# A change to a kernel

A Trainium2 kernel in raw Bass. Each change is traced through the code before it is run; then its result is given, and at the end why.

## The inputs

The reference program's inputs, by name, type and shape:

~~~text
L0_attn_x: float32 [16, 1024, 256]
L0_attn_log_A: float32 [256, 32]
L0_attn_B_w: float32 [32, 256]
L0_attn_B_b: float32 [32]
L0_attn_C_w: float32 [32, 256]
L0_attn_C_b: float32 [32]
L0_attn_D_skip: float32 [256]
L0_attn_dt_w: float32 [256, 256]
L0_attn_dt_b: float32 [256]
L0_ffn_wg: float32 [256, 8]
L0_ffn_w1: float32 [8, 256, 1024]
L0_ffn_b1: float32 [8, 1024]
L0_ffn_w2: float32 [8, 1024, 256]
L0_ffn_b2: float32 [8, 256]
~~~

## The kernel

This version passes the check below. Parts that the changes do not touch are left out, as marked.

~~~python
from contextlib import ExitStack
import concourse.bass as bass
from concourse import mybir
ALU = mybir.AluOpType
ACT = mybir.ActivationFunctionType
AX = mybir.AxisListType.X
F32 = mybir.dt.float32
BF16 = mybir.dt.bfloat16
I32 = mybir.dt.int32
P = 128
EPS = 1e-5
def ssm_moe(nc, x, log_a, bc_wt, bc_b, d_skip, dt_wt, dt_b, wg, w1, b1_t, w2, b2,
            ident_d, upper_d, emin_d, iota_d, tokval_d, rsum_d, out):
    B, S, D = x.shape
    T = B * S
    N = log_a.shape[1] // 2
    R = 4
    RD = P // R
    NJ = N // R
    NQ = D // RD
    E, _, H = w1.shape
    CAP = 2 * T // E
    NT = T // P
    KD = D // P
    HALF = S // 2
    TB = HALF // P
    NG = 8
    HPB = N // NG
    STEPS = B * 2 * HPB
    SPE = STEPS // E
    SPS = 2 * HPB
    JPS = 2
    GPP = NQ // 2
    G = 4
    U = 4
    NGRP = NT // G
    HC = H // P
    SL = 2 * T // STEPS
    SJ = SL // P
    Q = S // NG
    LPE = CAP // P
    ROT = 2
    BIG = float(1 << 20)
    xf = x.rearrange("b s d -> (b s) d")
    outf = out.rearrange("b s d -> (b s) d")
    xn_d = nc.dram_tensor("xn_rows", [T, D + 2], F32, kind="Internal").ap()
    xnt_d = nc.dram_tensor("xn_transposed", [KD, P, T], F32, kind="Internal").ap()
    bc_d = nc.dram_tensor("bc_rows", [4 * 2 * N, S], F32, kind="Internal").ap()
    dt_d = nc.dram_tensor("dt_rows", [2 * D, S], F32, kind="Internal").ap()
    dtx_d = nc.dram_tensor("dtx_rows", [2 * D, S], F32, kind="Internal").ap()
    def groups(a):
        return a.rearrange("(i j p) d -> i p j d", p=P, j=G)
    with ExitStack() as ctx:
        def sb(name, shape, dt=F32):
            return ctx.enter_context(nc.sbuf_tensor(name, shape, dt))
        def sem(name):
            return ctx.enter_context(nc.semaphore(name))
        bank = ctx.enter_context(nc.psum_tensor("bank", [P, 8, 512], F32))
        ident = sb("ident", [P, P])
        upper = sb("upper", [P, P])
        ones = sb("ones", [P, P])
        emin = sb("emin", [P, E])
        iota = sb("iota", [P, E * LPE])
        tokval = sb("tokval", [P, 1])
        iota_pair = sb("iota_pair", [P, E * LPE, 2], BF16)
        col_h = sb("col_h", [P, 2 * NT], BF16)
        prt_h = sb("prt_h", [P, 2 * NT], BF16)
        num_h = sb("num_h", [P, 2 * NT], BF16)
        rsum = sb("rsum", [P, RD])
        dskip_m = sb("dskip_m", [P, KD, P])
        dskip = sb("dskip", [P, KD])
        wg_sb = sb("wg_sb", [P, KD, E])
        a_neg = sb("a_neg", [P, KD * N])
        dtw = sb("dtw", [P, KD, D])
        dtb = sb("dtb", [P, KD])
        bcw = sb("bcw", [P, KD, 2 * N])
        bcb = sb("bcb", [2 * N, 1])
        b1_sb = sb("b1_sb", [P, (E + 1) * HC])
        b2_row = sb("b2_row", [1, (E + 1) * D])
        w1_sb = sb("w1_sb", [P, KD, H])
        w2_sb = sb("w2_sb", [P, HC, D])
        HR = NG
        h = sb("h", [P, HR, S])
        bstat = sb("bstat", [P, G, 6])
        mv = sb("mv", [P, 2, G, 2])
        rstd = sb("rstd", [P, 2, G])
        eps_c = sb("eps_c", [P, 1])
        b_sb = sb("b_sb", [P, 2, S])
        c_sb = sb("c_sb", [P, 2, S])
        dt = sb("dt", [P, GPP, S])
        dtx = sb("dtx", [P, GPP, S])
        xt_in = dt[:].rearrange("p a t -> p (a t)").rearrange("p (a j d) -> p a j d", a=U, d=D)
        xn = h[:, 0:GPP].rearrange("p a t -> p (a t)").rearrange("p (a j d) -> p a j d", a=U, d=D)
        logit, pos, oh0, oh1 = (dtx[:, i, :].rearrange("p (i e) -> p i e", e=E) for i in range(4))
        oh = [oh0, oh1]
        HB = 4
# ... lines 97 to 103 left out
        OHB = 8
        oh_c = hc[:, 4:8].bitcast(BF16).rearrange("p a t -> p (a t)").rearrange("p (s i c r) -> p s i c r", s=2, c=E * LPE, r=2)
        gates = sb("gates", [P, NT, 2])
        UB = 4
# ... lines 108 to 117 left out
        dt_n = sb("dt_n", [P, KD, Q])
        dtx_n = sb("dtx_n", [P, KD, Q])
        xnt_out = b_sb[:].rearrange("p a (k t) -> p a k t", k=KD)
        y_t = sb("y_t", [P, 2, HALF])
        y_sb = sb("y_sb", [P, 2 * TB, D])
        zv = sb("zv", [P, KD, Q])
        za = sb("za", [P, KD, Q])
        ze = sb("ze", [P, KD, Q])
        bcv = sb("bcv", [2 * N, Q])
        gidx = sb("gidx", [P, SJ], I32)
        sidx = sb("sidx", [P, SJ], I32)
        xg = sb("xg", [P, 2, SJ, D + 2])
        gate2 = sb("gate2", [P, SJ])
        gate = sb("gate", [P, SJ])
        xgt = sb("xgt", [P, KD, SL])
        ht = sb("ht", [P, HC, SL])
        o_sb = sb("o_sb", [P, 2, SJ, D])
        y_ps = bank[:, 0:2, :]
        a_ps = [bank[:, 2 + 2 * i:4 + 2 * i, :].rearrange("p b c -> p (b c)") for i in range(2)]
        c_ps = bank[:, 6, :]
        m_ps = bank[:, 7, :].rearrange("p (c s) -> p c s", s=SL)
        map_ps = bank[:, 4, :]
        map_low, map_high = map_ps[:, 0:E * LPE], map_ps[:, E * LPE:2 * E * LPE]
        z_ps = bank[:, 6, 0:KD * Q]
        bc_ps = bank[0:2 * N, 6, KD * Q:(KD + 1) * Q]
        zl_ps = bank[:, 6, KD * Q:2 * KD * Q].rearrange("p (k t) -> p k t", k=KD)
        turn_ps = bank[:, 6, :].rearrange("p (k s) -> p k s", s=SL)
        waits_passed = sem("waits_passed")
        consts_in = sem("consts_in")
        weights_in = sem("weights_in")
        x_in = [sem(f"x_in{i}") for i in range(U)]
        stats_done = sem("stats_done")
        aggr_done = sem("aggr_done")
        std_done = sem("std_done")
        rstd_done = sem("rstd_done")
        xn_done = sem("xn_done")
        xn_out = [sem(f"xn_out{i}") for i in range(U)]
        xnt_st = [sem(f"xnt_st{i}") for i in range(2)]
        base_out = sem("base_out")
        sk_used = sem("sk_used")
        turned = sem("turned")
        xnt_done = sem("xnt_done")
        lt_done = sem("lt_done")
        lt_copied = sem("lt_copied")
        logits_done = sem("logits_done")
        dve_seq = sem("dve_seq")
        zeroed = sem("zeroed")
        pe_route = sem("pe_route")
# ... lines 166 to 198 left out
        scan_done = sem("scan_done")
        hc_done = sem("hc_done")
        nsum_done = sem("nsum_done")
        gate_mul = sem("gate_mul")
# ... lines 203 to 206 left out
        y_out = sem("y_out")
        prep_filled = sem("prep_filled")
        bcv_done = sem("bcv_done")
        v_done = sem("v_done")
        za_done = sem("za_done")
        ze_done = sem("ze_done")
        l_done = sem("l_done")
        dt_done = sem("dt_done")
        prep_done = sem("prep_done")
        FD = HC // 2
        FS = FD + SJ
        TURNED0, XNT0, LT0, LOGITS0, SCAN0, NSUM0 = U, 2, 2, 2, UB, 2
        NBASE = B
        OHQ = 2 * NT // OHB // NG
        OHP = OHB // 2
        def settle(eng):
            eng.sem_inc(waits_passed, 1)
        def start_at_one(eng, *sems):
            for s in sems:
                eng.sem_inc(s, 1)
        block = ctx.enter_context(nc.Block())
        @block.sync
        def _(sp):
            start_at_one(sp, *xn_out, b_st, dt_st, dtx_st)
            x_g, xn_g = groups(xf), groups(xn_d[:, 0:D])
            def load_x(par, grp):
                sp.dma_start(xt_in[:, par], x_g[bass.ds(grp, 1)].rearrange("a p j d -> (a p) j d")).then_inc(x_in[par], 16)
            for r in range(U):
                load_x(r, r)
            for dst, src in ((ident, ident_d), (upper, upper_d), (emin, emin_d), (iota, iota_d),
                             (tokval, tokval_d), (rsum, rsum_d), (dskip, d_skip),
                             (wg_sb, wg.rearrange("(k p) e -> p k e", p=P))):
                sp.dma_start(dst[:], src).then_inc(consts_in, 16)
            for dst, src in ((a_neg[:], log_a), (dtw[:], dt_wt.rearrange("(k p) e -> p k e", p=P)), (dtb[:], dt_b),
                             (bcw[:], bc_wt.rearrange("(k p) e -> p k e", p=P)), (bcb[:], bc_b),
                             (b1_sb[:, 0:E * HC], b1_t), (b1_sb[:, E * HC:(E + 1) * HC], b1_t[:, 0:HC]),
                             (b2_row[:, 0:E * D], b2.partition_broadcast(1)),
                             (b2_row[:, E * D:(E + 1) * D], b2[0:D].partition_broadcast(1))):
                sp.dma_start(dst, src).then_inc(weights_in, 16)
            def rows_out(grp, r):
                sp.wait_ge(xn_done, grp + 2)
                sp.dma_start(xn_g[bass.ds(grp, 1)].rearrange("a p j d -> (a p) j d"),
                             xn[:, r]).then_inc(xn_out[r], 16)
            with sp.Fori(0, NGRP // U - 1) as ii:
                for r in range(U):
                    rows_out(ii * U + r, r)
                    load_x(r, ii * U + r + U)
            for r in range(U):
                rows_out(NGRP - U + r, r)
                if r == 0:
                    load_x(0, 0)
            for r in range(2):
                sp.wait_ge(xnt_st[r], 16 * (NGRP // 2) + 1)
            for r in range(U):
                sp.wait_ge(xn_out[r], 16 * (NGRP // U) + 1)
                sp.wait_ge(x_in[r], 16 * (NGRP // U + (r == 0)))
            def load_xnt(par, b):
                src = xnt_d.rearrange("k p t -> p k t")[:, :, bass.ds(b * S, S)]
                sp.dma_start(xnt[:, par], src).then_inc(xnt_in, 16)
            def load_w1(e):
                src = w1[bass.ds(e, 1)].rearrange("a (k p) h -> p (a k) h", p=P)
                sp.dma_start(w1_sb[:], src).then_inc(w1_in, 16)
            def load_w2(e):
                src = w2[bass.ds(e, 1)].rearrange("a (c p) d -> p (a c) d", p=P)
                sp.dma_start(w2_sb[:], src).then_inc(w2_in, 16)
            def load_bc(dst, sem_in, row, jj):
                first = jj // (2 * NG) % 4 * 2 * N + row + jj % NG * R
                src = bc_d[bass.ds(first, R), :].unsqueeze(0).to_broadcast([RD, R, S])
                sp.dma_start(dst, src).then_inc(sem_in, 16)
            def load_b(buf, jj):
                load_bc(b_sb[:, buf, :], b_in[buf], N, jj)
            def load_c(buf, jj):
                load_bc(c_sb[:, buf, :], c_in[buf], 0, jj)
            def load_group(dst, src_d, sem_in, par, gh, gp):
                src = src_d[(par * NQ + gh * GPP + gp) * RD:(par * NQ + gh * GPP + gp + 1) * RD, :]
                sp.dma_start(dst[:, gp, :], src.unsqueeze(1).to_broadcast([RD, R, S])).then_inc(sem_in, 16)
            def load_dt(par, gh, gp):
                load_group(dt, dt_d, dt_in[gp], par, gh, gp)
            def load_dtx(par, gh, gp):
                load_group(dtx, dtx_d, dtx_in[gp], par, gh, gp)
            def store_bc(p, slot, q):
                sp.dma_start(bc_d[bass.ds(slot * 2 * N, 2 * N), bass.ds(q * Q, Q)], bcv[:]).then_inc(b_st, 16)
            def rows_of(t, par, q):
                return t[bass.ds(par * D, D), bass.ds(q * Q, Q)].rearrange("(k p) t -> p k t", p=P)
            def store_dt(p, par, q):
                sp.wait_ge(dt_done, p + 2)
                settle(sp)
                sp.dma_start(rows_of(dt_d, par, q), dt_n[:]).then_inc(dt_st, 16)
            def store_dtx(p, par, q):
                sp.wait_ge(prep_done, p + 2)
                settle(sp)
                sp.dma_start(rows_of(dtx_d, par, q), dtx_n[:]).then_inc(dtx_st, 16)
            load_xnt(0, 0)
            load_xnt(1, 1)
            rows = T // NBASE
            for i in range(NBASE):
                sp.dma_start(outf[i * rows:(i + 1) * rows].rearrange("(p r) d -> p (r d)", p=P),
                             xf[i * rows:(i + 1) * rows].rearrange("(p r) d -> p (r d)", p=P)).then_inc(base_out, 16)
            load_w1(0)
            load_w2(0)
            with sp.Fori(0, NG) as q:
                sp.wait_ge(bcv_done, q + 1)
                settle(sp)
                store_bc(q, 0, q)
                store_dt(q, 0, q)
                store_dtx(q, 0, q)
            sp.wait_ge(bcv_done, NG + 1)
            store_bc(NG, 1, 0)
            store_dt(NG, 1, 0)
            store_dtx(NG, 1, 0)
            sp.wait_ge(bcv_done, NG + 2)
            store_bc(NG + 1, 1, 1)
            sp.wait_ge(base_out, 16 * NBASE)
            sp.wait_ge(xnt_in, 32)
            sp.wait_ge(b_st, 16 * (NG + 2) + 1)
            sp.wait_ge(dt_st, 16 * (NG + 1) + 1)
            sp.wait_ge(dtx_st, 16 * (NG + 1) + 1)
# ... lines 324 to 333 left out
            with sp.Fori(0, E) as e:
                for s in range(SPE):
# ... lines 336 to 342 left out
                    def next_dtx(gp):
                        sp.wait_ge(u_ready, st * NG + 4 + gp + 2)
                        settle(sp)
                        sp.wait_ge(dtx_st, 16 * NG * (b + gh + 1) + 1)
                        settle(sp)
                        load_dtx(npar, ngh, gp)
                    def next_dt(gp):
                        sp.wait_ge(a_ready, st * NG + 4 + gp + 2)
                        settle(sp)
                        sp.wait_ge(dt_st, 16 * NG * (b + gh + 1) + 1)
                        settle(sp)
                        load_dt(npar, ngh, gp)
                    def next_b(j):
                        sp.wait_ge(u_ready, st * NG + 4 * j + 3 + 2)
                        settle(sp)
                        sp.wait_ge(b_st, 16 * NG * (b + (2 if s % SPS == SPS - 1 else 1)) + 1)
                        settle(sp)
                        load_b(j, 2 * st + 2 + j)
                    def next_c(j):
                        sp.wait_ge(c_ready, 4 * st + (1 if j == 1 else 3) + 2)
                        settle(sp)
                        load_c(j, 2 * st + 2 - j)
                    last = ng == HPB - 1
                    if ng == 1:
# ... lines 367 to 369 left out
                        settle(sp)
                        src = xnt_d.rearrange("k p t -> p k t")[:, gh, bass.ds((b + 2) % B * S, S)]
                        sp.dma_start(xnt[:, bo, gh, :], src).then_inc(xnt_in, 16)
                    next_b(0)
                    if last:
# ... lines 375 to 394 left out
                    next_c(0)
                    sp.wait_ge(bcv_done, NG + 2 + st + 1)
                    settle(sp)
                    store_bc(NG + 2 + st, seq2 % 4, q2)
# ... lines 399 to 419 left out
        def _(pe):
            def turn(dst, src, start):
                return pe.matmul(dst, src, ident[:], start=start, stop=True, is_transpose=True, skip_group_check=True)
            pe.sem_inc(turned, TURNED0)
            pe.sem_inc(logits_done, LOGITS0)
# ... lines 425 to 427 left out
            def turn_group(grp, r):
                pe.wait_ge(xn_done, grp + 2)
                pe.wait_ge(xnt_done, grp - 1 + XNT0)
                for k in range(KD):
                    for j in range(G):
                        mm = turn(bank[:, 2 * (r % 2) + k, j * P:(j + 1) * P], xn[:, r % U, j, k * P:(k + 1) * P], True)
                mm.then_inc(turned, 1)
            def logits_group(grp, r):
                pe.wait_ge(xnt_done, grp + 1 + XNT0)
                for k in range(KD):
                    mm = pe.matmul(bank[0:E, 6 + r % 2, :], wg_sb[:, k, :], xnt_out[:, r % 2, k, :],
                                   start=(k == 0), stop=(k == KD - 1))
                mm.then_inc(lt_done, 1)
            def turn_logits(grp, r):
                pe.wait_ge(lt_copied, grp + 1)
                for j in range(G):
                    mm = pe.matmul(lg_ps[:, bass.ds((grp * G + j) * E, E)], lt_sb[:, r % 2, j * P:(j + 1) * P],
                                   ident[0:E, 0:E], start=True, stop=True)
                mm.then_inc(logits_done, 1)
# ... lines 447 to 452 left out
            for r in range(U):
                logits_group(NGRP - U + r, r)
                if r < U - 1:
                    turn_group(NGRP - U + r + 1, r + 1)
                turn_logits(NGRP - U + r, r)
            def prep_z(par, q):
                for g in range(KD):
                    for k in range(KD):
                        src = xnt[:, bass.ds(par, 1), k, bass.ds(q * Q, Q)].rearrange("p a t -> p (a t)")
                        mm = pe.matmul(z_ps[:, g * Q:(g + 1) * Q], dtw[:, k, g * P:(g + 1) * P], src,
                                       start=(k == 0), stop=(k == KD - 1))
                return mm
            def prep_bc(par, q):
                for k in range(KD):
                    src = xnt[:, bass.ds(par, 1), k, bass.ds(q * Q, Q)].rearrange("p a t -> p (a t)")
                    mm = pe.matmul(bc_ps, bcw[:, k, :], src, start=(k == 0), stop=(k == KD - 1))
                return mm
            def prep(p, par, q):
                pe.wait_ge(dt_done, p + 1)
                prep_z(par, q)
                prep_bc(par, q).then_inc(prep_filled, 1)
            def count(k):
                pe.wait_ge(gate_in, k + 1)
                ohf = oh[k].rearrange("p i e -> p (i e)")
                for c in range(2):
                    pe.matmul(bank[:, c, :], upper[:], ohf[:, c * 512:(c + 1) * 512], start=True, stop=True)
                    mm = pe.matmul(bank[:, 2 + c, :], ones[:], ohf[:, c * 512:(c + 1) * 512], start=True, stop=True)
                mm.then_inc(pe_route, 1)
            for k in range(2):
                count(k)
                if k == 0:
                    pe.wait_ge(gate_out, 1)
            pe.wait_ge(map_cleared, 1)
            pe.wait_ge(weights_in, 16 * 9)
            pe.wait_ge(xnt_in, 32)
            with pe.Fori(0, NG) as q:
                prep(q, 0, q)
                for o in range(OHQ):
                    n = q * OHQ + o
                    pe.wait_ge(oh_ready, n + 1)
                    pe.wait_ge(low_ready, n + 1)
                    for r in range(OHB):
                        i, k = r // 2, r % 2
                        pe.matmul(map_low, oh_low[:, o % 2, i, :, k], oh_c[:, o % 2, i, :, k],
                                  start=False, stop=True, skip_group_check=True)
                        mm = pe.matmul(map_high, oh_high[:, o % 2, i, :, k], oh_c[:, o % 2, i, :, k],
                                       start=False, stop=True, skip_group_check=True)
                    mm.then_inc(oh_used, 1)
            def turn_slots(buf):
                for kk in range(KD):
                    for j in range(SJ):
                        mm = turn(turn_ps[:, kk, j * P:(j + 1) * P], xg[:, buf, j, kk * P:(kk + 1) * P], True)
                mm.then_inc(xgt_filled, 1)
            def sum_states(th):
                for c in range(GPP):
                    mm = pe.matmul(y_ps[c * RD:(c + 1) * RD, th, :], rsum[:], hc[:, GPP * th + c, :],
                                   start=False, stop=True, skip_group_check=True, tile_position=(0, c * RD))
                mm.then_inc(nsum_done, 1)
            def turn_y(th):
                for tb in range(TB):
                    mm = turn(y_ps[:, th, tb * P:(tb + 1) * P], y_t[:, th, tb * P:(tb + 1) * P], True)
                mm.then_inc(yt_turned, 1)
            def add_skip(par, gh, th):
                pe.matmul(y_ps[:, th, :], dskip_m[:, gh, :],
                          xnt[:, bass.ds(par, 1), gh, th * HALF:(th + 1) * HALF].rearrange("p a t -> p (a t)"),
                          start=True, stop=True, skip_group_check=True).then_inc(sk_used, 1)
            for p in (NG, NG + 1):
# ... lines 520 to 524 left out
            with pe.Fori(0, E) as e:
                for st_e in range(SPE):
# ... lines 527 to 529 left out
                    hf = 2 * b + gh
                    ex = e + st_e // (SPE - ROT)
                    def free(f):
                        pe.wait_ge(evac_done, st * FS + f + 1)
                        settle(pe)
                    def moe_up(f):
                        if f == 0:
                            pe.wait_ge(w1_in, 16 * (ex + 1))
                            pe.wait_ge(xgt_done, st + 1)
                        free(f)
                        for c in range(2):
                            ch = 2 * f + c
                            for kk in range(KD):
                                mm = pe.matmul(m_ps[:, c, :], w1_sb[:, kk, ch * P:(ch + 1) * P], xgt[:, kk, :],
                                               start=(kk == 0), stop=(kk == KD - 1))
                        mm.then_inc(fill_done, 1)
                    def moe_down(j):
                        if j == 0:
                            pe.wait_ge(w2_in, 16 * (ex + 1))
                        free(FD + j)
                        for c in range(HC):
                            pe.matmul(m_ps[:, j, :], ht[:, c, j * P:(j + 1) * P], w2_sb[:, c, :],
                                      start=(c == 0), stop=False)
                        pe.matmul(m_ps[:, j, :], ones[0:1, :], b2_row[:, bass.ds(ex * D, D)],
                                  start=False, stop=True).then_inc(fill_done, 1)
                    def quad(i):
                        pe.wait_ge(hc_done, st * 4 + i + 2)
                        sum_states(i % 2)
                    def prepare():
                        par, q = (b + 1 + (s + 2) // NG) % 2, (s + 2) % NG
                        pe.wait_ge(xnt_in, 16 * (hf + 2 + ng // 2))
                        pe.wait_ge(hc_done, st * 4 + 3)
                        settle(pe)
                        prep_z(par, q)
                        prep_bc(par, q).then_inc(prep_filled, 1)
                    def y_turned(th):
                        pe.wait_ge(yt_ready, 2 * hf + th + 1)
                        turn_y(th)
                    def skip(th):
                        pe.wait_ge(y_evac, 2 * hf + th + 2)
                        settle(pe)
                        add_skip(b % 2, gh, th)
                    moe_up(0)
                    moe_up(1)
                    quad(0)
                    moe_up(2)
                    if ng == 0:
                        y_turned(0)
                    prepare()
                    moe_up(3)
                    if ng == 0:
                        skip(0)
                    quad(1)
                    pe.wait_ge(xg_in, 16 * SJ * (st + 2))
                    pe.wait_ge(hc_done, st * 4 + 4)
                    turn_slots((s + 1) % 2)
                    if ng == 0:
                        y_turned(1)
                    moe_down(0)
                    quad(2)
                    if ng == 0:
                        skip(1)
                    moe_down(1)
                    quad(3)
            for th in range(2):
                pe.wait_ge(hc_done, STEPS * 4 + th + 2)
                sum_states(th)
                pe.wait_ge(yt_ready, 2 * 2 * B + th + 1)
                turn_y(th)
        @block.scalar
        def _(act):
# ... lines 601 to 604 left out
            def std(par):
                return act.activation(rstd[:, par, :], mv[:, par, :, 1], ACT.Sqrt, bias=eps_c[:, 0:1])
            xnt_g = xnt_d.rearrange("k p (i t) -> i p k t", t=G * P)
            std(0).then_inc(std_done, 1)
            with act.Fori(0, NGRP // U) as ii:
                for r in range(U):
                    grp = ii * U + r
                    act.wait_ge(aggr_done, grp + 2)
                    act.wait_ge(xn_done, grp + 1)
                    std((r + 1) % 2).then_inc(std_done, 1)
                    act.wait_ge(turned, grp + 1 + TURNED0)
                    act.wait_ge(xnt_st[r % 2], 16 * (ii * (U // 2) + r // 2) + 1)
                    act.wait_ge(lt_done, grp - 1 + LT0)
                    act.activation(xnt_out[:, r % 2].rearrange("p k t -> p (k t)"),
                                   bank[:, 2 * (r % 2):2 * (r % 2) + 2, :].rearrange("p b c -> p (b c)"),
                                   ACT.Copy).then_inc(xnt_done, 1)
                    act.wait_ge(xnt_done, grp + 1 + XNT0)
                    act.dma_start(xnt_g[bass.ds(grp, 1)].rearrange("a p k t -> (a p) k t"),
                                  xnt_out[:, r % 2]).then_inc(xnt_st[r % 2], 16)
                    act.wait_ge(lt_done, grp + 1 + LT0)
                    act.wait_ge(logits_done, grp - 1 + LOGITS0)
                    settle(act)
                    act.activation(lt_sb[:, r % 2, :], bank[0:E, 6 + r % 2, :], ACT.Copy).then_inc(lt_copied, 1)
            act.preload_act_table_set("natural_log_exp_and_others")
            act.wait_ge(weights_in, 16 * 9)
            act.activation(a_neg[:], a_neg[:], ACT.Exp).then_inc(setup_act, 1)
            act.wait_ge(setup_act, 1)
            act.mul(a_neg[:], a_neg[:], -1.0).then_inc(setup_act, 1)
            act.wait_ge(gate_in, 3)
            act.activation(e2, e2, ACT.Exp).then_inc(setup_act, 1)
            act.wait_ge(setup_act, 3)
            act.wait_ge(gates_ready, 1)
            act.dma_start(xn_d[:, D:D + 2].rearrange("(i p) d -> p i d", p=P), gates[:]).then_inc(gates_out, 16)
            def evac_z(p):
                act.wait_ge(dt_done, p + 1)
                for g in range(KD):
                    ins = act.activation(zv[:, g, :], z_ps[:, g * Q:(g + 1) * Q], ACT.Identity, bias=dtb[:, g:g + 1])
                return ins
            def evac_bc(p):
                act.wait_ge(b_st, 16 * p + 1)
                return act.activation(bcv[:], bc_ps, ACT.Identity, bias=bcb[:, 0:1])
            def evac_prep(p):
                act.wait_ge(prep_filled, p + 1)
                evac_z(p).then_inc(v_done, 1)
                evac_bc(p).then_inc(bcv_done, 1)
            def softplus(p):
                act.activation(za[:], zv[:], ACT.Abs).then_inc(za_done, 1)
                act.wait_ge(za_done, p + 1)
                act.activation(ze[:], za[:], ACT.Exp, scale=-1.0).then_inc(ze_done, 1)
            def log_part(p):
                act.wait_ge(ze_done, p + 1)
                act.activation(zl_ps, ze[:], ACT.Ln, bias=1.0).then_inc(l_done, 1)
            def low_part(n, buf):
                act.wait_ge(ohp_done, n + 1)
                act.activation(oh_low[:, buf].rearrange("p i c r -> p (i c r)"),
                               oh_p[:, buf].rearrange("p i c r -> p (i c r)"), ACT.Copy,
                               scale=tokval[:, 0:1]).then_inc(low_ready, 1)
            with act.Fori(0, NG) as q:
                for o in range(OHQ):
                    low_part(q * OHQ + o, o % 2)
                    if o == 0:
                        evac_prep(q)
                        act.wait_ge(v_done, q + 1)
                    if o == 1:
                        softplus(q)
                    if o == 2:
                        log_part(q)
            for p in (NG, NG + 1):
                evac_prep(p)
                act.wait_ge(v_done, p + 1)
                softplus(p)
                log_part(p)
            def decay(k, col):
                act.activation(a_ps[k % 2], dt[:, k % GPP, :], ACT.Exp, scale=a_neg[:, col:col + 1]).then_inc(a_ready, 1)
            def slots_in(turned):
                act.wait_ge(xgt_filled, turned)
                act.activation(xgt[:], turn_ps, ACT.Copy).then_inc(xgt_done, 1)
                act.wait_ge(xgt_done, turned)
            def y_down(th, value):
                act.wait_ge(nsum_done, value)
                act.activation(y_t[:, th, :], y_ps[:, th, :], ACT.Copy).then_inc(yt_ready, 1)
            def y_up(th, gh, turned):
                act.wait_ge(yt_turned, turned)
                act.activation(y_sb[:, th * TB:(th + 1) * TB, gh * P:(gh + 1) * P],
                               y_ps[:, th, :].rearrange("p (j d) -> p j d", d=P), ACT.Copy).then_inc(y_evac, 1)
# ... lines 690 to 697 left out
            with act.Fori(0, E) as e:
                for st_e in range(SPE):
                    b, s = e * (SPE // SPS) + st_e // SPS, st_e % SPS
                    st = b * SPS + s
                    gh, ng = s // HPB, s % HPB
                    hf = 2 * b + gh
                    p = NG + 2 + st
                    ex = e + st_e // (SPE - ROT)
                    def filled(f):
                        act.wait_ge(fill_done, st * FS + f + 1)
                        settle(act)
                    def up_out(f):
                        filled(f)
                        for c in range(2):
                            ch = 2 * f + c
                            ins = act.activation(ht[:, ch, :], m_ps[:, c, :], ACT.Relu,
                                                 bias=b1_sb[:, bass.ds(ex * HC + ch, 1)])
                        ins.then_inc(evac_done, 1)
                    def prep_out():
                        act.wait_ge(prep_filled, p + 1)
                        evac_z(p).then_inc(v_done, 1)
                        evac_bc(p).then_inc(bcv_done, 1)
                        act.wait_ge(bcv_done, p + 1)
                    def down_out(j):
                        if j == 0:
                            act.wait_ge(o_scattered, 16 * SJ * (st + 1))
                            act.wait_ge(gate_ready, st + 2)
                        filled(FD + j)
                        act.activation(o_sb[:, s % 2, j, :], m_ps[:, j, :], ACT.Copy,
                                       scale=gate[:, j:j + 1]).then_inc(evac_done, 1)
                    def c_copy(i):
                        if i == 0:
                            act.wait_ge(c_in[1], 16 * (st + 2))
                            act.wait_ge(dt_done, p + 2)
                        else:
                            if i == 2:
                                act.wait_ge(c_in[0], 16 * (st + 1))
                            act.wait_ge(hc_done, 4 * st + i + 1)
                        j, th = (0 if i in (2, 3) else 1), i % 2
                        act.activation(c_ps, c_sb[:, j, th * HALF:(th + 1) * HALF], ACT.Copy).then_inc(c_ready, 1)
                    def gates_in():
                        act.wait_ge(xg_in, 16 * SJ * (st + 1))
                        settle(act)
                        for j in range(SJ):
                            ins = act.activation(gate2[:, j:j + 1], xg[:, s % 2, j, D + 1:D + 2], ACT.Copy,
                                                 scale=slot_k[:, bass.ds((st + ROT) * SJ + j, 1), 1])
                        ins.then_inc(gate_mul, 1)
                        act.wait_ge(gate_mul, st + 1)
                        settle(act)
                        for j in range(SJ):
                            ins = act.activation(gate[:, j:j + 1], xg[:, s % 2, j, D:D + 1], ACT.Identity,
                                                 scale=slot_k[:, bass.ds((st + ROT) * SJ + j, 1), 0], bias=gate2[:, j:j + 1])
                        ins.then_inc(gate_ready, 1)
                    def lay_gather():
                        act.wait_ge(xg_in, 16 * SJ * (st + 2))
                        settle(act)
                        act.activation(gidx[:], slot_tok[:, bass.ds((st + ROT + 2) * SJ + SJ, SJ)], ACT.Copy).then_inc(gidx_done, 1)
                    def lay_scatter():
                        act.wait_ge(o_scattered, 16 * SJ * (st + 2))
                        settle(act)
                        act.activation(sidx[:], slot_dst[:, bass.ds((st + ROT + 1) * SJ, SJ)], ACT.Copy).then_inc(sidx_done, 1)
                    for k in range(NG):
                        tk, ts = (k + 2) % NG, s + (k + 2) // NG
                        tng, tgh = ts % HPB, ts // HPB % 2
                        if k == 3:
                            prep_out()
                            c_copy(2)
                        if tng == 0 and tk < GPP:
                            act.wait_ge(dt_in[tk], 16 * (2 * b + ts // HPB + 1))
                        act.wait_ge(scan_done, st * NG + k + 1 + SCAN0)
                        decay(tk, (JPS * tng + tk // GPP) * NQ + tgh * GPP + tk % GPP)
                        if k == 0:
                            up_out(0)
                            c_copy(1)
                            gates_in()
                        if k == 1:
                            up_out(1)
                            if ng == 0:
                                y_down(0, 4 * st + 1 + NSUM0)
                        if k == 2:
                            up_out(2)
                            if ng == 0:
                                if gh == 1:
                                    act.wait_ge(y_out, 16 * 2 * (b + 1))
                                y_up(0, 1 - gh, 2 * hf + 1)
                            lay_gather()
                        if k == 4:
                            up_out(3)
                            if ng == 0:
                                y_down(1, 4 * st + 2 + NSUM0)
                            slots_in(st + 2)
                            act.wait_ge(v_done, p + 1)
                            softplus(p)
                            c_copy(3)
# ... lines 792 to 794 left out
                        if k == 6:
                            down_out(0)
                            act.wait_ge(hc_done, 4 * st + 5)
                            log_part(p)
                        if k == 7:
                            c_copy(0)
                            down_out(1)
                            lay_scatter()
            act.wait_ge(hc_done, 4 * STEPS + 2)
            act.activation(c_ps, c_sb[:, 1, HALF:S], ACT.Copy).then_inc(c_ready, 1)
            act.wait_ge(y_out, 16 * 2 * B)
            for th in range(2):
                y_down(th, 4 * STEPS + th + 1 + NSUM0)
                y_up(th, 1, 2 * 2 * B + th + 1)
        @block.gpsimd
        def _(pool):
            start_at_one(pool, u_ready, prep_done)
            pool.memset(o_sb[:], 0.0).then_inc(zeroed, 1)
            pool.memset(y_sb[:], 0.0).then_inc(zeroed, 1)
            def dtx_part(p, par, q):
                pool.wait_ge(dt_done, p + 2)
                pool.wait_ge(dtx_st, 16 * p + 1)
                settle(pool)
                pool.tensor_tensor(dtx_n[:], dt_n[:],
                                   xnt[:, bass.ds(par, 1), :, bass.ds(q * Q, Q)].rearrange("p a k t -> p (a k) t"),
                                   ALU.mult).then_inc(prep_done, 1)
            with pool.Fori(0, NG) as q:
                dtx_part(q, 0, q)
            dtx_part(NG, 1, 0)
            def gather(nx, buf, j):
                if j == 0:
                    pool.wait_ge(gidx_done, nx + 1)
                    pool.wait_ge(gate_ready, nx)
                    settle(pool)
                rows = bass.IndirectOffsetOnAxis(ap=gidx[:, j:j + 1], axis=0)
                pool.indirect_dma_start(xg[:, buf, j, :], None, xn_d, rows,
                                        bounds_check=T - 1, oob_is_err=False).then_inc(xg_in, 16)
            def scatter(st, buf, j, added):
                if j == 0:
                    pool.wait_ge(sidx_done, st + 1)
                    pool.wait_ge(evac_done, st * FS + 1)
                    if added is not None:
                        pool.wait_ge(y_out, 16 * added)
                    settle(pool)
                rows = bass.IndirectOffsetOnAxis(ap=sidx[:, j:j + 1], axis=0)
                pool.indirect_dma_start(outf, rows, o_sb[:, buf, j, :], None, bounds_check=T - 1, oob_is_err=False,
                                        compute_op=ALU.add).then_inc(o_scattered, 16)
            def add_y(hf, th):
                pool.dma_start(groups(outf)[bass.ds(hf, 1)].rearrange("a p j d -> (a p) j d"),
                               y_sb[:, th * TB:(th + 1) * TB, :], accum_op=ALU.add).then_inc(y_out, 16)
            pool.wait_ge(gates_out, 16)
# ... lines 846 to 848 left out
            for j in range(SJ):
                rows = bass.IndirectOffsetOnAxis(ap=gidx[:, j:j + 1], axis=0)
                pool.indirect_dma_start(xg[:, 0, j, :], None, xn_d, rows,
                                        bounds_check=T - 1, oob_is_err=False).then_inc(xg_in, 16)
# ... lines 853 to 859 left out
            for j in range(SJ):
                rows = bass.IndirectOffsetOnAxis(ap=sidx[:, j:j + 1], axis=0)
                pool.indirect_dma_start(outf, rows, o_sb[:, 1, j, :], None, bounds_check=T - 1, oob_is_err=False,
                                        compute_op=ALU.add).then_inc(o_scattered, 16)
# ... lines 864 to 898 left out
        def _(dve):
            start_at_one(dve, xn_done, hc_done, dt_done)
            seq = [0]
            def link(ins):
                seq[0] += 1
                ins.then_inc(dve_seq, 1)
                dve.wait_ge(dve_seq, seq[0])
            dve.memset(eps_c[:], EPS)
            dve.memset(ones[:], 1.0)
            dve.memset(slot_dst[:], 2 * T)
            dve.memset(slot_tok[:], 0).then_inc(setup_dve, 1)
            dve.wait_ge(setup_dve, 1)
            def stats(par):
                for j in range(G):
                    ins = dve.bn_stats(bstat[:, j, :], xt_in[:, par, j, :])
                return ins
            def aggr(par):
                for j in range(G):
                    ins = dve.bn_aggr(mv[:, par, j, :], bstat[:, j, :])
                return ins
# ... lines 919 to 922 left out
            with dve.Fori(0, NGRP // U) as ii:
                for r in range(U):
# ... lines 925 to 938 left out
                    for j in range(G):
                        ins = dve.tensor_scalar(xn[:, r, j, :], xt_in[:, r, j, :], mv[:, s2, j, 0:1],
                                                rstd[:, s2, j:j + 1], ALU.subtract, ALU.mult)
                    ins.then_inc(xn_done, 1)
            dve.wait_ge(logits_done, NGRP + LOGITS0)
# ... lines 944 to 952 left out
            for k in range(2):
# ... lines 954 to 961 left out
                dve.sem_inc(gate_in, 1)
            dve.tensor_tensor(e2, mx[1], mx[0], ALU.subtract).then_inc(gate_in, 1)
            def prep_dt(p):
                dve.wait_ge(l_done, p + 1)
                dve.wait_ge(dt_st, 16 * p + 1)
                dve.wait_ge(prep_done, p + 1)
                dve.scalar_tensor_tensor(out=dt_n[:], in0=zv[:], scalar=0.0, in1=zl_ps,
                                         op0=ALU.max, op1=ALU.add).then_inc(dt_done, 1)
            tot = bank[:, 2:4, :].rearrange("p b c -> p (b c)").rearrange("p (i e) -> p i e", e=E)
            before = bank[:, 0:2, :].rearrange("p b c -> p (b c)").rearrange("p (i e) -> p i e", e=E)
            for k in range(2):
                dve.wait_ge(pe_route, k + 1)
                for ee in range(E):
                    init = 0.0 if k == 0 else map_g[:, ee:ee + 1]
                    ins = dve.tensor_tensor_scan(pos[:, :, ee], ones[:, 0:NT], tot[:, :, ee], init, ALU.mult, ALU.add)
                link(ins)
                if k == 0:
                    dve.tensor_copy(map_g[:, 0:E], pos[:, NT - 1, :])
                link(dve.tensor_tensor(logit, pos, tot, ALU.subtract))
                link(dve.tensor_tensor(logit, logit, before, ALU.add))
                link(dve.tensor_tensor(logit, logit, oh[k], ALU.mult))
# ... lines 983 to 986 left out
                link(dve.tensor_copy(col[:, k, :], tmp_i2))
                link(dve.tensor_tensor(prt[:, k, :], loc[k], col[:, k, :], ALU.subtract))
                link(dve.tensor_scalar(prt[:, k, :], prt[:, k, :], 1.0 / LPE, None, ALU.mult))
                link(dve.tensor_scalar(idx[k], idx[k], float(E), float(LPE), ALU.add, ALU.mult))
# ... lines 991 to 1005 left out
            def wide(t, n):
                return t[:, 0:n, :].unsqueeze(1).to_broadcast([P, OHP, n, 2])
            def pairs(t, g, n):
                return t[:, bass.ds(g * OHB, OHB)].rearrange("p (i r) -> p i r", r=2).unsqueeze(2).to_broadcast([P, OHP, n, 2])
            with dve.Fori(0, NG) as q:
                for o in range(OHQ):
# ... lines 1012 to 1037 left out
            def weigh(st, i):
                j, th = (0 if i in (2, 3) else 1), i % 2
                dve.wait_ge(c_ready, 4 * st + i + 2)
                dve.wait_ge(nsum_done, 4 * st + i - 1 + NSUM0)
                dve.wait_ge(scan_done, st * NG + (4 if j == 0 else 0) + SCAN0)
                dve.tensor_tensor(hc[:, GPP * th:GPP * (th + 1), :], h[:, GPP * j:GPP * (j + 1), th * HALF:(th + 1) * HALF],
                                  c_ps.unsqueeze(1).to_broadcast([P, GPP, HALF]), ALU.mult).then_inc(hc_done, 1)
            dve.memset(y_ps.rearrange("p b c -> p (b c)"), 0.0).then_inc(nsum_done, NSUM0)
            dve.memset(h[:, GPP:2 * GPP, :], 0.0).then_inc(scan_done, SCAN0)
            with dve.Fori(0, STEPS) as st:
                for k in range(NG):
                    dve.wait_ge(u_ready, st * NG + k + 2)
                    dve.wait_ge(a_ready, st * NG + k + 2)
                    if k % GPP == 0:
                        dve.wait_ge(hc_done, 4 * st + (1 if k == 0 else 3))
                    dve.tensor_tensor_scan(h[:, k, :], a_ps[k % 2], u[:, k % UB, :], 0.0,
                                           ALU.mult, ALU.add).then_inc(scan_done, 1)
# ... lines 1055 to 1059 left out
def kernel(**inputs):
# ... lines 1061 to 1065 left out
    D = x.shape[2]
    N = g["L0_attn_log_A"].shape[1]
    E, H = g["L0_ffn_b1"].shape
    T = x.shape[0] * x.shape[1]
# ... lines 1070 to 1073 left out
    arrays = {
# ... lines 1075 to 1084 left out
        "w2": g["L0_ffn_w2"],
        "b2": g["L0_ffn_b2"].reshape(-1),
        "ident_d": np.eye(P, dtype=np.float32),
        "upper_d": np.triu(np.ones((P, P), np.float32), 1),
        "emin_d": np.tile(np.arange(E, dtype=np.float32) - E, (P, 1)),
        "iota_d": np.tile(np.arange(E * lpe, dtype=np.float32), (P, 1)),
# ... lines 1091 to 1095 left out
    args = [nc.dram_tensor(n, a.shape, mybir.dt.from_np(a.dtype), kind="ExternalInput").ap() for n, a in arrays.items()]
    out = nc.dram_tensor("out_rows", x.shape, F32, kind="ExternalOutput").ap()
# ... lines 1098 to 1101 left out
~~~

## The check

Each version is built for the chip and then run in the instruction-level simulator with its race detector on. The run must end, and the outputs must be finite and agree with the reference within bounds. A version can fail by a data race, a semaphore race, a deadlock, NaN or inf, wrong values, a read of memory that it has not written, or a refusal by the build. The simulator fills memory that was never written with NaN and refuses most reads of bytes that still belong to an earlier tile.

## Change 1, to the kernel above

~~~diff
--- before.py
+++ after.py
@@ -76,7 +76,9 @@
         bcw = sb("bcw", [P, KD, 2 * N])
         bcb = sb("bcb", [2 * N, 1])
         b1_sb = sb("b1_sb", [P, (E + 1) * HC])
-        b2_row = sb("b2_row", [1, (E + 1) * D])
+        BR = 65
+        b2_parts = sb("b2_parts", [BR, (E + 1) * D], BF16)
+        ones_h = sb("ones_h", [BR, P], BF16)
         w1_sb = sb("w1_sb", [P, KD, H])
         w2_sb = sb("w2_sb", [P, HC, D])
         HR = NG
@@ -132,6 +134,8 @@
         xgt = sb("xgt", [P, KD, SL])
         ht = sb("ht", [P, HC, SL])
         o_sb = sb("o_sb", [P, 2, SJ, D])
+        b2_rest = w2_sb[0:BR].rearrange("p c d -> p (c d)")
+        b2_high, b2_mid = (ht[0:BR, i * HC // 2:(i + 1) * HC // 2, :].bitcast(BF16).rearrange("p c s -> p (c s)") for i in range(2))
         y_ps = bank[:, 0:2, :]
         a_ps = [bank[:, 2 + 2 * i:4 + 2 * i, :].rearrange("p b c -> p (b c)") for i in range(2)]
         c_ps = bank[:, 6, :]
@@ -145,6 +149,8 @@
         waits_passed = sem("waits_passed")
         consts_in = sem("consts_in")
         weights_in = sem("weights_in")
+        b2_split = sem("b2_split")
+        bc_filled = sem("bc_filled")
         x_in = [sem(f"x_in{i}") for i in range(U)]
         stats_done = sem("stats_done")
         aggr_done = sem("aggr_done")
@@ -240,8 +246,7 @@
             for dst, src in ((a_neg[:], log_a), (dtw[:], dt_wt.rearrange("(k p) e -> p k e", p=P)), (dtb[:], dt_b),
                              (bcw[:], bc_wt.rearrange("(k p) e -> p k e", p=P)), (bcb[:], bc_b),
                              (b1_sb[:, 0:E * HC], b1_t), (b1_sb[:, E * HC:(E + 1) * HC], b1_t[:, 0:HC]),
-                             (b2_row[:, 0:E * D], b2.partition_broadcast(1)),
-                             (b2_row[:, E * D:(E + 1) * D], b2[0:D].partition_broadcast(1))):
+                             (b2_rest, b2.partition_broadcast(BR))):
                 sp.dma_start(dst, src).then_inc(weights_in, 16)
             def rows_out(grp, r):
                 sp.wait_ge(xn_done, grp + 2)
@@ -303,6 +308,7 @@
                 sp.dma_start(outf[i * rows:(i + 1) * rows].rearrange("(p r) d -> p (r d)", p=P),
                              xf[i * rows:(i + 1) * rows].rearrange("(p r) d -> p (r d)", p=P)).then_inc(base_out, 16)
             load_w1(0)
+            sp.wait_ge(b2_split, 8)
             load_w2(0)
             with sp.Fori(0, NG) as q:
                 sp.wait_ge(bcv_done, q + 1)
@@ -469,8 +475,8 @@
                 return mm
             def prep(p, par, q):
                 pe.wait_ge(dt_done, p + 1)
-                prep_z(par, q)
-                prep_bc(par, q).then_inc(prep_filled, 1)
+                prep_z(par, q).then_inc(prep_filled, 1)
+                prep_bc(par, q).then_inc(bc_filled, 1)
             def count(k):
                 pe.wait_ge(gate_in, k + 1)
                 ohf = oh[k].rearrange("p i e -> p (i e)")
@@ -483,7 +489,8 @@
                 if k == 0:
                     pe.wait_ge(gate_out, 1)
             pe.wait_ge(map_cleared, 1)
-            pe.wait_ge(weights_in, 16 * 9)
+            pe.wait_ge(b2_split, 8)
+            pe.wait_ge(weights_in, 16 * 8)
             pe.wait_ge(xnt_in, 32)
             with pe.Fori(0, NG) as q:
                 prep(q, 0, q)
@@ -550,18 +557,21 @@
                         for c in range(HC):
                             pe.matmul(m_ps[:, j, :], ht[:, c, j * P:(j + 1) * P], w2_sb[:, c, :],
                                       start=(c == 0), stop=False)
-                        pe.matmul(m_ps[:, j, :], ones[0:1, :], b2_row[:, bass.ds(ex * D, D)],
+                        pe.matmul(m_ps[:, j, :], ones_h[:], b2_parts[:, bass.ds(ex * D, D)],
                                   start=False, stop=True).then_inc(fill_done, 1)
                     def quad(i):
                         pe.wait_ge(hc_done, st * 4 + i + 2)
                         sum_states(i % 2)
-                    def prepare():
-                        par, q = (b + 1 + (s + 2) // NG) % 2, (s + 2) % NG
+                    par, q = (b + 1 + (s + 2) // NG) % 2, (s + 2) % NG
+                    def prepare_bc():
                         pe.wait_ge(xnt_in, 16 * (hf + 2 + ng // 2))
+                        pe.wait_ge(hc_done, st * 4 + 2)
+                        settle(pe)
+                        prep_bc(par, q).then_inc(bc_filled, 1)
+                    def prepare_z():
                         pe.wait_ge(hc_done, st * 4 + 3)
                         settle(pe)
-                        prep_z(par, q)
-                        prep_bc(par, q).then_inc(prep_filled, 1)
+                        prep_z(par, q).then_inc(prep_filled, 1)
                     def y_turned(th):
                         pe.wait_ge(yt_ready, 2 * hf + th + 1)
                         turn_y(th)
@@ -570,12 +580,13 @@
                         settle(pe)
                         add_skip(b % 2, gh, th)
                     moe_up(0)
+                    prepare_bc()
                     moe_up(1)
                     quad(0)
                     moe_up(2)
                     if ng == 0:
                         y_turned(0)
-                    prepare()
+                    prepare_z()
                     moe_up(3)
                     if ng == 0:
                         skip(0)
@@ -626,7 +637,7 @@
                     settle(act)
                     act.activation(lt_sb[:, r % 2, :], bank[0:E, 6 + r % 2, :], ACT.Copy).then_inc(lt_copied, 1)
             act.preload_act_table_set("natural_log_exp_and_others")
-            act.wait_ge(weights_in, 16 * 9)
+            act.wait_ge(weights_in, 16 * 8)
             act.activation(a_neg[:], a_neg[:], ACT.Exp).then_inc(setup_act, 1)
             act.wait_ge(setup_act, 1)
             act.mul(a_neg[:], a_neg[:], -1.0).then_inc(setup_act, 1)
@@ -645,6 +656,7 @@
                 return act.activation(bcv[:], bc_ps, ACT.Identity, bias=bcb[:, 0:1])
             def evac_prep(p):
                 act.wait_ge(prep_filled, p + 1)
+                act.wait_ge(bc_filled, p + 1)
                 evac_z(p).then_inc(v_done, 1)
                 evac_bc(p).then_inc(bcv_done, 1)
             def softplus(p):
@@ -713,11 +725,14 @@
                             ins = act.activation(ht[:, ch, :], m_ps[:, c, :], ACT.Relu,
                                                  bias=b1_sb[:, bass.ds(ex * HC + ch, 1)])
                         ins.then_inc(evac_done, 1)
-                    def prep_out():
+                    def bc_out():
+                        act.wait_ge(bc_filled, p + 1)
+                        evac_bc(p).then_inc(bcv_done, 1)
+                        act.wait_ge(bcv_done, p + 1)
+                    def z_out():
                         act.wait_ge(prep_filled, p + 1)
                         evac_z(p).then_inc(v_done, 1)
-                        evac_bc(p).then_inc(bcv_done, 1)
-                        act.wait_ge(bcv_done, p + 1)
+                        act.wait_ge(v_done, p + 1)
                     def down_out(j):
                         if j == 0:
                             act.wait_ge(o_scattered, 16 * SJ * (st + 1))
@@ -760,7 +775,7 @@
                         tk, ts = (k + 2) % NG, s + (k + 2) // NG
                         tng, tgh = ts % HPB, ts // HPB % 2
                         if k == 3:
-                            prep_out()
+                            z_out()
                             c_copy(2)
                         if tng == 0 and tk < GPP:
                             act.wait_ge(dt_in[tk], 16 * (2 * b + ts // HPB + 1))
@@ -768,6 +783,7 @@
                         decay(tk, (JPS * tng + tk // GPP) * NQ + tgh * GPP + tk % GPP)
                         if k == 0:
                             up_out(0)
+                            bc_out()
                             c_copy(1)
                             gates_in()
                         if k == 1:
@@ -811,6 +827,20 @@
             start_at_one(pool, u_ready, prep_done)
             pool.memset(o_sb[:], 0.0).then_inc(zeroed, 1)
             pool.memset(y_sb[:], 0.0).then_inc(zeroed, 1)
+            pool.memset(b2_parts[:], 0.0)
+            pool.memset(ones_h[:], 1.0).then_inc(b2_split, 1)
+            pool.wait_ge(weights_in, 16 * 8)
+            pool.tensor_copy(b2_high, b2_rest).then_inc(b2_split, 1)
+            pool.wait_ge(b2_split, 2)
+            pool.tensor_tensor(b2_rest, b2_rest, b2_high, ALU.subtract).then_inc(b2_split, 1)
+            pool.wait_ge(b2_split, 3)
+            pool.tensor_copy(b2_mid, b2_rest).then_inc(b2_split, 1)
+            pool.wait_ge(b2_split, 4)
+            pool.tensor_tensor(b2_rest, b2_rest, b2_mid, ALU.subtract).then_inc(b2_split, 1)
+            pool.wait_ge(b2_split, 5)
+            for part, (row, src) in enumerate(((0, b2_high), (32, b2_mid), (64, b2_rest))):
+                pool.tensor_copy(b2_parts[row:row + 1, 0:E * D], src[row:row + 1, :])
+                pool.tensor_copy(b2_parts[row:row + 1, E * D:(E + 1) * D], src[row:row + 1, 0:D]).then_inc(b2_split, 1)
             def dtx_part(p, par, q):
                 pool.wait_ge(dt_done, p + 2)
                 pool.wait_ge(dtx_st, 16 * p + 1)
~~~

### Trace

1. The diff, hunk by hunk.
   - `b2_row` goes; `b2_parts` [65, (E+1)*D] BF16 and `ones_h` [65, 128] BF16 come.
   - `b2_rest` views `w2_sb`; `b2_high` and `b2_mid` view the halves of `ht` as BF16.
   - New semaphores `b2_split` and `bc_filled`.
   - The two b2 loads become one, into `b2_rest`.
   - SP waits `b2_split` 8 before `load_w2(0)`.
   - `prep` signals z and bc separately.
   - PE waits `b2_split` 8 and `weights_in` 128.
   - The bias matmul takes the new operands.
   - `prepare` splits into `prepare_bc` (after `moe_up(0)`) and `prepare_z` (old place).
   - ACT waits `weights_in` 128; `evac_prep` waits both fills; `prep_out` splits into `bc_out` (k=0) and `z_out` (k=3).
   - Pool gains the b2 split.

2. Sizes. `m_ps` holds two SL blocks in one bank of 512, so SL=256 and SJ=2; SL = S/HPB with HALF=512 gives S=1024, HPB=4, N=32, Q=128. Two turned blocks in bank 6 give KD=2, D=256. Four `moe_up` calls give HC=8. `count` uses 1024 columns, so B*E=128; B=16, E=8 fits the map's 512 columns. Hence SPE=16, SPS=8, FS=6.

3. Do the views match? `w2_sb[0:65]` is 8*256 = 2048 columns, equal to E*D. Each half of `ht` is 4*256 fp32 = 2048 BF16 columns. The load's source, `b2.partition_broadcast(65)`, is [65, 2048]. `b2_parts` has 2304 columns, 4608 bytes, and `ones_h` 256, against 9216 for the old row. Space shrinks.

4. `weights_in`: `a_neg`, `dtw`, `dtb`, `bcw`, `bcb`, two `b1_sb`, `b2_rest` make eight, so 128. Pool, PE and ACT wait for exactly 16*8. Any wait in the left-out lines cannot be checked.

5. `b2_split` by hand: `ones_h` memset 1, high copy 2, first subtract 3, mid copy 4, second subtract 5, then one per part: 6, 7, 8. Pool waits 2, 3, 4, 5 stand after the matching increments, and one engine makes all of them. SP and PE wait for the total, 8. No other writer exists.

6. Is some Pool instruction unsignalled? The `b2_parts` memset and the first copy of each pair carry no increment. The Trainium skill's GPSIMD page says consecutive Pool instructions are no barrier between cores, but each core starts N+1 after its own share of N, and completion needs all eight cores. So the next instruction's increment covers both. The memset is therefore complete before the wait for 5 lets copies write rows 0, 32, 64. The two copies of a pair touch disjoint columns.

7. Is the arithmetic right? Every one of 65 partitions holds the whole b2. high = bf16(b2), rest = b2 - high, mid = bf16(rest), rest -= mid; row 64 receives bf16 of the last residue. Copies stay on one partition: rows 0, 32 and 64 in both operands. The other rows are zero by the memset over all 2304 columns. With ones the matmul sums three parts, about fp32 precision. The pad columns 2048..2303 take `src[row, 0:D]`, matching ex=8. Operands share K=65 and start partition 0, both BF16, output fp32 [128, 256] in bank 7; it ends a group begun with `start=(c == 0)`. Pool's operands are all in SBUF.

8. Who else uses the scratch? `load_w2(0)` follows SP's wait for 8, when the last read of `b2_rest` is complete. `ht` is first written by `up_out`, after `fill_done` from PE, and PE passed `b2_split` 8 before its loops. Both handovers close. Could this hang? Pool needs only `weights_in`, which SP issues early, before its wait.

9. Prologue prep. `prep(p)` now increments `prep_filled` while `prep_bc` still writes bank 6. Could ACT read then? `evac_prep` waits `prep_filled` and `bc_filled`, both p+1, before either read. The next `prep` waits `dt_done` p+1, which follows `l_done`, after both evacuations on ACT. The two extra trips p=8, 9 are partly left out for PE, but `evac_prep` expects the same counts. That leaves `bc_filled` = 10.

10. Main loop counts: p = 10+st, so `bc_out` waits 11+st. Step 0's `prepare_bc` makes 11; st=50 makes 61; the last, st=127, makes 138. All match. `prep_filled` has the same numbers.

11. Is bank 6 free at `prepare_bc`? It waits `hc_done` 4st+2. `hc_done` starts at 1 and `weigh(st, i)` brings it to 4st+i+2, so this is `weigh(st, 0)` complete, the last reader of `c_copy(0)`. That copy waited `dt_done` for the preceding prep, so `zl_ps` has been read. The next ACT write is `c_copy(1)`, after `bc_out` in ACT order and after its explicit `bcv_done` wait. PE meanwhile runs `moe_up(1)` in bank 7 and then quad(0) in bank 0. Bank 6 has one user at a time.

12. And at `prepare_z`? It waits 4st+3, `weigh(st, 1)`, which needs `c_copy(1)`, itself after the bc evacuation. ACT's `z_out` waits `prep_filled`, then `v_done`, and only then runs `c_copy(2)`. `turn_slots` waits 4st+4 as before. Clearing bits over bank 6 harms nothing, since no accumulation is open across these phases.

13. Does the earlier wait make a cycle? ACT at k=0: decay, `up_out(0)`, `bc_out`. `bc_out` needs PE past `moe_up(0)` and `weigh(st, 0)`. That weigh needs `c_copy(0)` from the former step, `nsum_done` 4st+1 (the former step's quad(2)) and `scan_done` 8st+2. None needs PE after `moe_up(0)`. ACT's old `c_copy(1)` waited for the same weigh at this place, so ACT's dependence on that weigh is not new.

14. `evac_bc` waits `b_st` 16p+1 at k=0 instead of k=3. For st=5 that is 15 stores, the last issued by SP in step 4 after `next_c(0)`, which needs `c_ready` 21, `c_copy(3)` of step 4 at k=4. The printed waits of SP before it are met in step 4. Lines 375 to 394 are left out; no verdict rests on them.

15. `xnt_in`: only `prepare_bc` waits, but it precedes `prepare_z` on PE. At s=6 the wait is 16*(2b+4): two full loads plus one per half through hf=2b+1, the last issued at s=5. Met. Any release of `xnt` through `prep_filled` still covers both reads, since bc comes first in the loop.

16. `store_bc` can see `bcv_done` sooner; does a DRAM slot get overwritten early? It stands after `next_c(0)`, which waits for `c_copy(3)`, later than the old evacuation point. That order holds.

17. Forecast: no fault found. The riskiest access is `prepare_bc` writing bank 6 between `c_copy(0)` and `c_copy(1)`; `pe.wait_ge(hc_done, st * 4 + 2)` and `bc_out` before `c_copy(1)` close it. The residual risk is in left-out lines.

Verdict before the run: it passes the check (chance of passing: 88 in 100).

### Result

The version passed the check. It also gave the right result on a Trainium2 chip.

## Why change 1 passed

A near version failed with a data race:

~~~text
PsumBankConflict: PSUM bank conflict (core 0): Activation READ(bank) and the earlier PE WRITE(bank) both use PSUM bank 6, partitions 0-31, and nothing orders them: the earlier instruction is PE instruction #462 and engine Activation is only synchronized with PE instructions through #460.
Prior Instruction I-2555 :  PE Matmult out=[dt.float32@bank_set+3328:[[4096, 64], [1, 128]]] in=[dt.float32@xnt_set:R[PE_tmp_2549][[4096, 128], [1, 128]], dt.float32@bcw_set+64:[[128, 128], [1, 64]]] start_tensor_calc=False stop_tensor_calc=True tile_size=(128, 64) tile_position=(0, 0)  update:S[bc_filled]++1
[cut]
~~~

From that version to this one:

~~~diff
--- before.py
+++ after.py
@@ -657,6 +657,6 @@
             def evac_prep(p):
                 act.wait_ge(prep_filled, p + 1)
+                act.wait_ge(bc_filled, p + 1)
                 evac_z(p).then_inc(v_done, 1)
-                act.wait_ge(bc_filled, p + 1)
                 evac_bc(p).then_inc(bcv_done, 1)
             def softplus(p):
@@ -729,4 +729,5 @@
                         act.wait_ge(bc_filled, p + 1)
                         evac_bc(p).then_inc(bcv_done, 1)
+                        act.wait_ge(bcv_done, p + 1)
                     def z_out():
                         act.wait_ge(prep_filled, p + 1)
~~~

The easiest place to break was the prologue `prep`. The change splits its one signal: `prep_z(par, q).then_inc(prep_filled, 1)` now fires while `prep_bc(par, q)` may still be writing. Both outputs lie in bank 6, `z_ps` in columns 0-255 and `bc_ps` from column 256. `prep_filled` alone therefore no longer frees the bank for ACT. In the kernel before the change, `prep_filled` came from `prep_bc` and covered both.

This version keeps `act.wait_ge(bc_filled, p + 1)` ahead of `evac_z(p)` in `evac_prep`. The near version put that wait after `evac_z(p)`. Its message names a PE write at `bank_set+3328` (6*512 + 256, 64 partitions, updating `bc_filled`) against an ACT read of bank 6. ACT was synchronized only through PE #460, and the write was #462: likely the last `prep_z` matmul and the second `prep_bc` matmul. The read is cut off; likely it is `evac_z`.

The rule, from the message and the Trainium skill's PSUM page, is that two engines must be ordered per bank and quadrant, even on disjoint columns. In the main loop `prepare_bc` precedes `prepare_z`, so `prep_filled` covers both writes. Those two writes wait for `hc_done` 4st+2 and 4st+3, and `turn_slots`, PE's other bank 6 write there, for 4st+4.

The trace in hindsight. Step 9 decided it: it asked whether ACT could read bank 6 while `prep_bc` still writes, and closed that on both waits standing "before either read". The near run confirms that placement. Steps 10 to 13 rightly close the main loop; the counts 11, 61 and 138 recompute.



Steps 4, 9, 14 and 15 touch left-out lines: other `weights_in` waits, the PE trips p=8 and 9, the SP waits before `next_c(0)`, and any `xnt` release. Step 2 picked B=16 and E=8 by fit; E=8 follows from step 3's equal widths. The passing run leaves no failure on those lines for this input. The other changed line of the near pair, the `bcv_done` wait in `bc_out`, was not run separately.

To carry over. When one completion signal is split between two matmul groups that share a PSUM bank and quadrant, and the second group does not wait for the reader, check that the reader waits for the later group's signal before its first read of that bank, even when it reads only the columns of the group that finished first.
